# A change to a kernel

A Trainium2 kernel in raw Bass. Each change is traced through the code before it is run; then its result is given, and at the end why.

## The inputs

From the reference program:

~~~python
kernel_name = 'mk_audio_tower_d1_tok_aud1d512_r4_f5ffe8'
~~~

The reference program's inputs, by name, type and shape:

~~~text
x: float32 [64, 4000]
L0_attn_W_in: float32 [644, 128]
L0_attn_conv_w: float32 [384, 1, 4]
L0_attn_conv_b: float32 [384]
L0_attn_dt_bias: float32 [4]
L0_attn_A_log: float32 [4]
L0_attn_D: float32 [4]
L0_attn_norm_w: float32 [256]
L0_attn_W_out: float32 [128, 256]
L0_ffn_gate_w: float32 [128, 16]
L0_ffn_w1: float32 [16, 128, 512]
L0_ffn_b1: float32 [16, 512]
L0_ffn_w2: float32 [16, 512, 128]
L0_ffn_b2: float32 [16, 128]
L0_ffn_sw1: float32 [128, 512]
L0_ffn_sb1: float32 [512]
L0_ffn_sw2: float32 [512, 128]
L0_ffn_sb2: float32 [128]
~~~

## The kernel

This version passes the check below. Parts that the changes do not touch are left out, as marked.

~~~python
from contextlib import ExitStack
import numpy as np
import concourse.bass as bass
from concourse import mybir
F32 = mybir.dt.float32
F16 = mybir.dt.float16
BF16 = mybir.dt.bfloat16
I32 = mybir.dt.int32
U32 = mybir.dt.uint32
ALU = mybir.AluOpType
ACT = mybir.ActivationFunctionType
AX = mybir.AxisListType
B, S = 64, 33
HOP = 128
NBLK = S + 1
TOK = 3 * S
T = -(-B // 3)
PAIRS = T // 2
BANKS = -(-T // 4)
PAIR = 2 * TOK
NTOK = B * S
D, DIN, NST, NH, HD = 128, 256, 64, 4, 64
E, HID, HC = 16, 512, 4
CAP = NTOK // E
EPS = 1e-5
MAIN = 128
LEFT = CAP - MAIN
NL = E * LEFT
SLOTB = 16
SLOTA = -(-CAP // SLOTB)
ROW = D + E
GROUPS = 3
BIG = 4096.0
VALUE0 = T * TOK // 2
XCUT = ((0, 2), (2, 6), (6, 12), (12, 17), (17, 22))
NORM1 = ((0, 8), (8, 16), (16, T))
NORM2 = ((0, 12), (12, 16), (16, 20), (20, T))
N2_V = (8, 9, 16, 18, 20)
N2_A = (0, 1, 2, 3, 4, 5, 6, 7, 13, 14, 15, 17, 19, 21)
N2_P = (10, 11, 12)
DIGITS = 15
ABOVE = -280.5
ENOUGH = 8 * ABOVE + CAP - 0.5
SEGC = 15
SEGS = -(-T * NH // SEGC)
WORK = 7500
HALF = E // 2
AHEAD = 11
def program(nc, a):
    ctx = ExitStack()
    with ctx:
        def sb(name, shape, dt=F32):
            return ctx.enter_context(nc.sbuf_tensor(name, shape, dt))
        def sem(name):
            return ctx.enter_context(nc.semaphore(name))
# ... lines 56 to 62 left out
        rows = sb("rows", [TOK, 8])
        dt_bias, a_log = rows[:, 0:NH], rows[:, NH:2 * NH]
        tri = sb("tri", [TOK, TOK])
        seg = sb("seg", [TOK, TOK + S])
        later, upto = seg[:, 0:TOK], seg[:, TOK:TOK + S]
        ident = sb("ident", [128, 128])
        ones = sb("ones", [128, TOK])
        gate_w = sb("gate_w", [128, E])
        sw1 = sb("sw1", [128, HID])
        sw2 = sb("sw2", [128, HC, D])
        sb2 = sb("sb2", [TOK, D])
        biases = sb("biases", [128, HC + E * HC + E])
        sb1, b1, b2 = biases[:, 0:HC], biases[:, HC:HC + E * HC], biases[:, HC + E * HC:]
# ... lines 76 to 79 left out
        def const(n):
            nonlocal at
            at += n
            return consts[:, at - n:at]
        same_e = const(128)
        below = const(128)
        digits = const(4 * (DIGITS + 1))
        digit_i = const(5 * (DIGITS + 1)).bitcast(I32).rearrange("p (m k) -> p m k", k=5)
        iota16 = const(16)
        value = const(T)
        diag = const(HALF)
        earlier = const(NL)
        own_e = const(E)
        valid = const(1)
        invalid = const(1)
# ... lines 95 to 115 left out
        def carve(p, *shape):
            n = int(np.prod(shape))
            used[0] += n
            assert used[0] <= WORK
            ap = work[0:p, used[0] - n:used[0]]
            names = "abcd"[:len(shape)]
            if len(shape) == 1:
                return ap
            return ap.rearrange(f"p ({' '.join(names)}) -> p {' '.join(names)}", **dict(zip(names[1:], shape[1:])))
# ... lines 125 to 150 left out
        mx = sb("mx", [TOK, T])
        den = sb("den", [TOK, T])
        rden = sb("rden", [TOK, T])
        ex = sb("ex", [TOK, T, E])
        prob = sb("prob", [TOK, 8 * GROUPS, E])
        pse = sb("pse", [128, GROUPS, TOK])
# ... lines 157 to 164 left out
        same16 = sb("same16", [128, 128], F16)
        m6 = sb("m6", [128, 2, GROUPS, TOK])
        ge = sb("ge", [128, GROUPS, TOK])
        even = ge[:, :, :].bitcast(I32)
        signs = hits[:, 2, :, :]
        rank = sb("rank", [128, 2, GROUPS, TOK])
        tot = sb("tot", [128, 6])
        pre = sb("pre", [128, 6])
        off = sb("off", [128, 6])
        pos = sb("pos", [128, GROUPS, TOK])
        pos_i = sb("pos_i", [TOK, E, T], I32)
        pa_i = sb("pa_i", [TOK, E, T], I32)
        pb_i = sb("pb_i", [TOK, E, T], I32)
        pa_h = sb("pa_h", [TOK, E, T], F16)
        pb_h = sb("pb_h", [TOK, E, T], F16)
        iota_t = sb("iota_t", [TOK, SLOTB, T], F16)
        value16 = sb("value16", [TOK, T], F16)
        slide16 = sb("slide16", [128, 2 * MAIN], F16)
        ones16 = sb("ones16", [128, NL], F16)
        hotV = o[:, :, :].rearrange("p t c -> p (t c)")[:, 0:T * E * SLOTA // 2].bitcast(F16)\
            .rearrange("p (e n t) -> p e n t", e=E, n=SLOTA)
        hotA = xT[0:TOK, 1, 0:T * E * SLOTA // 2].bitcast(F16).rearrange("p (e n t) -> p e n t", e=E, n=SLOTA)
# ... lines 187 to 199 left out
        ps = ctx.enter_context(nc.psum_tensor("ps", [128, 8, 512], F32))
# ... lines 201 to 211 left out
        prep_v, prep_p, exp_a_ok = sem("prep_v"), sem("prep_p"), sem("exp_a_ok")
# ... lines 213 to 222 left out
        lg_mm, sm_v, sm_a, prob_ok, pT_mm, pT_sb, tab_st = (sem(n) for n in (
            "lg_mm", "sm_v", "sm_a", "prob_ok", "pT_mm", "pT_sb", "tab_st"))
        cmp_ok, sign_ok, even_ok, cnt_mm, srch_v, l1_mm, hid_ok, l2_mm, stg_ok = (sem(n) for n in (
            "cmp_ok", "sign_ok", "even_ok", "cnt_mm", "srch_v", "l1_mm", "hid_ok", "l2_mm", "stg_ok"))
        out_st = [sem("out_st0"), sem("out_st1")]
        tot_ok, off_mm, pos_ok, posT_mm, hot_ok, lst_mm = (sem(n) for n in (
            "tot_ok", "off_mm", "pos_ok", "posT_mm", "hot_ok", "lst_mm"))
        zero_ok, odd_st = sem("zero_ok"), sem("odd_st")
        added, joined = [sem("added0"), sem("added1")], sem("joined")
        hot_a = sem("hot_a")
        dg_ok, idx_mm, idx_ok, dgl_ok = sem("dg_ok"), sem("idx_mm"), sem("idx_ok"), sem("dgl_ok")
        left_idx_ok = sem("left_idx_ok")
        got_ld = [sem(f"got_ld{n}") for n in range(E + 1)]
        xe_mm, xe_sb, e1_mm, e1_ok, e2_mm, ye_ok, yt_mm, ys_ok = (sem(n) for n in (
            "xe_mm", "xe_sb", "e1_mm", "e1_ok", "e2_mm", "ye_ok", "yt_mm", "ys_ok"))
        yel_ok, left_ok, left_mm, dup_ok = sem("yel_ok"), sem("left_ok"), sem("left_mm"), sem("dup_ok")
        table_dram = nc.dram_tensor("table_dram", (T * TOK, ROW), F32).ap()
        out = a["out"]
        odd_dram = nc.dram_tensor("odd_dram", (NTOK, D), F32).ap()
        block = ctx.enter_context(nc.Block())
        def tile_of(ap, t, n=1):
            return ap[:, bass.ds(t * TOK, n * TOK)]
        def by_seq(ap):
            return ap.rearrange("p (s k) -> p s k", k=S)
        def pair(i):
            return not isinstance(i, int) or 0 <= i < PAIRS
        def steady(eng, block_):
            with eng.Fori(0, (PAIRS - 4) // 2) as r:
                for q in range(2):
                    block_(2 * r + (3 + q), (3 + q) % 2)
            for i in range(3 + 2 * ((PAIRS - 4) // 2), PAIRS + 2):
                block_(i, i % 2)
        def seg_part(c):
            return slice(c * SEGC, min((c + 1) * SEGC, T * NH))
        def seg_bank(c):
            return ps[0:TOK, (4, 7, 5)[c % 3], 0:S * (min((c + 1) * SEGC, T * NH) - c * SEGC)]
        def first_pair(i):
            return isinstance(i, int) and i == 0
        def last(i):
            return isinstance(i, int) and i == PAIRS - 1
        def ps_h(t, n=1):
            return psf[0:TOK, bass.ds(t * 128, n * 128)]
        XA, XB, BC = ps[:, 0, 0:PAIR], ps[:, 0, PAIR:2 * PAIR], ps[:, 1, 0:PAIR]
        Z = ps[:, 2, 0:2 * PAIR]
        G = ps[0:TOK, 3, 0:2 * TOK].rearrange("p (j k) -> p j k", j=2)
        Y = ps[:, 4:6, 0:PAIR]
        XR = ps[0:TOK, 6, :].rearrange("p (j c) -> p j c", j=2)
        O, O_last = (ps[0:TOK, b, 0:2 * (D + 1)].rearrange("p (j c) -> p j c", j=2) for b in (7, 5))
        @block.sync
        def _(sp):
            for dst, name, key in (
# ... lines 274 to 283 left out
                sp.dma_start(dst, a[name]).then_inc(ld[key], 16)
            sp.wait_ge(zero_ok, 1)
            sp.dma_start(odd_dram.rearrange("(p r) c -> p r c", r=B // 2),
                         zero[0:NTOK // (B // 2), :].unsqueeze(1).broadcast_to([NTOK // (B // 2), B // 2, D])).then_inc(odd_st, 16)
            sp.wait_ge(prob_ok, 2)
            sp.dma_start(table_dram.rearrange("(t p) c -> p t c", p=TOK), table[:, :, :]).then_inc(tab_st, 16)
# ... lines 290 to 298 left out
        def _(pe):
            def project(p):
                if pair(p) and pair(p - 1):
                    pe.wait_ge(taps, 3 * p)
                if pair(p):
                    pe.matmul(BC, w_in[:, 512:640], tile_of(uT, 2 * p, 2), start=True, stop=True).then_inc(bc_mm, 1)
                    for dst, c in ((XA, 256), (XB, 384)):
                        mm = pe.matmul(dst, w_in[:, c:c + 128], tile_of(uT, 2 * p, 2), start=True, stop=True)
                    mm.then_inc(x_mm, 1)
# ... lines 308 to 375 left out
            def turn_tiles(t0, t1):
                for t in range(t0, t1):
                    pe.wait_ge(ua_ok if t % 2 else u_ok, t // 2 + 1)
                    pe.transpose(psf[:, t * 128:t * 128 + TOK], u[:, t, 0:D], ident[0:TOK, 0:TOK]).then_inc(uT_mm, 1)
# ... lines 380 to 394 left out
            for c in range(SEGS):
# ... lines 396 to 398 left out
                pe.matmul(seg_bank(c), later, spread[:, seg_part(c), :].rearrange("p t n -> p (t n)"),
                          start=True, stop=True).then_inc(seg_mm, 1)
            pe.wait_ge(prep_v, 1)
            for i in range(3):
                block_mm(i, i % 2)
            steady(pe, block_mm)
            def l1(p):
                for c in range(HC):
                    mm = pe.matmul(ps[:, 2 * (p % 2) + c // 2, (c % 2) * PAIR:(c % 2 + 1) * PAIR],
                                   sw1[:, c * 128:(c + 1) * 128], tile_of(uT, 2 * p, 2), start=True, stop=True)
                mm.then_inc(l1_mm, 1)
            def l2(p):
                pe.wait_ge(hid_ok, p + 1)
                if p >= 2:
                    pe.wait_ge(stg_ok, p - 1)
                for j in range(2):
                    for c in range(HC):
                        mm = pe.matmul(ps[0:TOK, 4 + p % 2, j * D:(j + 1) * D], hid[:, p % 2, c, j * TOK:(j + 1) * TOK],
                                       sw2[:, c, :], start=(c == 0), stop=(c == HC - 1))
                mm.then_inc(l2_mm, 1)
# ... lines 419 to 422 left out
            def turn2(t0, t1):
                for t in range(t0, t1):
                    if t in N2_V:
                        pe.wait_ge(u2_ok, N2_V.index(t) + 1)
                    elif t in N2_A:
                        pe.wait_ge(u2a_ok, N2_A.index(t) + 1)
                    else:
                        pe.wait_ge(u2p_ok, N2_P.index(t) + 1)
                    if t == 20:
                        pe.wait_ge(o_sb, PAIRS)
                    pe.transpose(psf[:, t * 128:t * 128 + TOK], table[:, t, 0:D], ident[0:TOK, 0:TOK]).then_inc(u2T_mm, 1)
            def logits(t0, t1):
                for t in range(t0, t1):
                    pe.wait_ge(u2T_sb, t // 4 + 1)
                    mm = pe.matmul(ps[0:TOK, 6, t * E:(t + 1) * E], tile_of(uT, t), gate_w[:, :], start=True, stop=True)
                return mm
# ... lines 439 to 449 left out
            for g in range(GROUPS):
                mm = pe.transpose(ps[:, 7, g * TOK:(g + 1) * TOK],
                                  prob[:, 8 * g:8 * g + 8, :].rearrange("p t e -> p (t e)"), ident[0:TOK, 0:TOK])
            mm.then_inc(pT_mm, 1)
            l1(1)
            pe.wait_ge(ld["sw2"], 16)
            pe.wait_ge(prep_p, 9)
            pe.wait_ge(pT_sb, 1)
            for m in range(DIGITS):
                pe.wait_ge(cmp_ok, m + 1)
                pe.wait_ge(sign_ok, m + 1)
                pe.matmul(ps[:, 7, 0:3], same16[:, :], cnt[:, :], start=True, stop=True).then_inc(cnt_mm, 1)
                if m % 2:
                    l1(m // 2 + 2)
                else:
                    l2(m // 2)
            l1(9)
            pe.wait_ge(tot_ok, 1)
            pe.matmul(ps[:, 7, 0:6], same_e, pre[:, :], start=True, stop=False)
            pe.matmul(ps[:, 7, 0:6], below, tot[:, :], start=False, stop=True).then_inc(off_mm, 1)
            l2(8)
            pe.wait_ge(pos_ok, 1)
            for g in range(GROUPS):
                mm = pe.transpose(ps[0:TOK, 6, g * 128:(g + 1) * 128], pos[:, g, :], ident[:, :])
            mm.then_inc(posT_mm, 1)
            l1(10)
            l2(9)
            def index_column(k):
                pe.wait_ge(dg_ok, k + 1)
                for n in range(SLOTA - 1):
                    mm = pe.matmul(ps[:, 2 + k, 0:HALF], slide16[:, MAIN - SLOTB * n:2 * MAIN - SLOTB * n],
                                   dg[:, k, :, n], start=(n == 0), stop=(n == SLOTA - 2))
                mm.then_inc(idx_mm, 1)
            def left_columns():
                pe.wait_ge(dgl_ok, 2)
                pe.wait_ge(idx_ok, 1)
                rows_ = dgl[:, :, :, :].rearrange("p k e r -> p (k e r)")
                pe.matmul(ps[0:NL, 2, 16:17], rows_, ones16[:, 0:1], start=True, stop=True)
                pe.matmul(ps[0:NL, 2, 32:32 + NL], ones16[:, :], rows_, start=True, stop=True).then_inc(idx_mm, 1)
            for k in range(2):
                pe.wait_ge(hot_ok, k + 1)
                es = slice(HALF * k, HALF * (k + 1))
                for t in range(T):
                    mm = pe.matmul(ps[:, 6 + k, 0:HALF * SLOTA], hotB[:, es, :, t].rearrange("p e n -> p (e n)"),
                                   hotV[:, es, :, t].rearrange("p e n -> p (e n)"), start=(t == 0), stop=(t == T - 1))
                mm.then_inc(lst_mm, 1)
                if k:
                    left_columns()
                index_column(k)
            l2(10)
            pe.wait_ge(ld["w1"], 16)
            pe.wait_ge(ld["w2"], 16)
            def first_left():
                pe.wait_ge(got_ld[E], 16)
                pe.transpose(ps[:, 7, 0:NL], got[0:NL, E, 0:D], ident[0:NL, 0:NL]).then_inc(xe_mm, 1)
            def first(e):
                pe.wait_ge(got_ld[e], 16)
                if e:
                    pe.wait_ge(xe_sb, e)
                pe.transpose(ps[:, 7 - (e + 1) % 2, 128:256], got[:, e, 0:D], ident[:, :]).then_inc(xe_mm, 1)
            def layer1(e):
                pe.wait_ge(xe_sb, e + 2)
                if e >= 2:
                    pe.wait_ge(e1_ok, e - 1)
                elif e:
                    pe.wait_ge(dup_ok, 1)
                b = 2 * (e % 2)
                for c in range(HC):
                    mm = pe.matmul(ps[:, b + c // 2, (c % 2) * CAP:(c % 2 + 1) * CAP], w1[:, e, c * 128:(c + 1) * 128],
                                   xe[:, e, :], start=True, stop=True)
                mm.then_inc(e1_mm, 1)
            def layer2(e):
                pe.wait_ge(e1_ok, e + 1)
                if e >= 2:
                    pe.wait_ge(ys_ok, e - 1)
                for c in range(HC):
                    mm = pe.matmul(ps[:, 4 + e % 2, 0:CAP], w2[:, e, c * D:(c + 1) * D], hid[:, e % 2, c, 0:CAP],
                                   start=(c == 0), stop=(c == HC - 1))
                mm.then_inc(e2_mm, 1)
            def turn(e):
                pe.wait_ge(ye_ok, e + 1)
                if e >= 2:
                    pe.wait_ge(ys_ok, e - 1)
                pe.transpose(ps[:, 4 + e % 2, 256:384], ye[:, e, 0:MAIN], ident[:, :]).then_inc(yt_mm, 1)
            first_left()
            first(0)
# ... lines 536 to 546 left out
            pe.wait_ge(yel_ok, 1)
            pe.transpose(ps[0:NL, 6, 0:D], yel[:, :], ident[:, :]).then_inc(yt_mm, 1)
            pe.wait_ge(left_ok, 1)
            pe.matmul(ps[0:NL, 6, 256:256 + D], eqm[:, :], yl[:, 0, :], start=True, stop=True).then_inc(left_mm, 1)
        @block.scalar
        def _(act):
# ... lines 553 to 565 left out
            def swish_bc(p, q):
                if pair(p):
                    act.wait_ge(conv_ok, 2 * p + 1)
                    if pair(p - 2):
                        act.wait_ge(g_mm, p - 1)
                    act.activation(bs[:, q, :], conv[0:NST, 2, :], ACT.Silu)
                    act.activation(cs[:, q, :], conv[NST:2 * NST, 2, :], ACT.Silu).then_inc(bc_ok, 1)
            def swish_x(p, q):
                if pair(p):
                    act.wait_ge(conv_ok, 2 * p + 2)
                    if pair(p - 2):
                        act.wait_ge(y_mm, p - 1)
                    act.activation(xs2[:, q, :, :], conv[:, 0:2, :], ACT.Silu).then_inc(xs_ok, 1)
# ... lines 579 to 605 left out
            def keep_h(g):
                n = min(4, T - 4 * g)
                act.wait_ge(h_mm, 4 * g + n)
                act.activation(h[:, 4 * g:4 * g + n, :].rearrange("p t c -> p (t c)"), ps_h(4 * g, n), ACT.Copy)\
                   .then_inc(h_sb, 1)
            def normalise(t0, t1, src, dst, ok):
                for t in range(t0 + 1, t1, 2):
                    act.activation(dst[:, t, 0:D], src[:, t, :], ACT.Identity, scale=rstd[:, t:t + 1],
                                   bias=shift[:, t:t + 1]).then_inc(ok, 1)
            def keep_turned(g, turned, kept):
                n = min(4, T - 4 * g)
                act.wait_ge(turned, 4 * g + n)
                act.activation(tile_of(uT, 4 * g, n).rearrange("p (t c) -> p t c", t=n),
                               psf[:, g * 512:g * 512 + n * 128].rearrange("p (t c) -> p t c", t=n)[:, :, 0:TOK],
                               ACT.Copy).then_inc(kept, 1)
# ... lines 621 to 641 left out
            act.wait_ge(a_step, 1)
            act.activation(zs[:, 0, 0:1], ident[:, 0:1], ACT.Ln, bias=1.0).then_inc(a_step, 1)
            act.activation(exp_a[:, :], a_log, ACT.Exp).then_inc(exp_a_ok, 1)
            act.wait_ge(dtx_ok, 1)
            act.activation(dt_abs, dt_x, ACT.Abs).then_inc(a_step, 1)
            act.wait_ge(a_step, 3)
            act.activation(dt_exp, dt_abs, ACT.Exp, scale=-1.0).then_inc(a_step, 1)
            act.wait_ge(a_step, 4)
            act.activation(dt_log, dt_exp, ACT.Ln, bias=1.0).then_inc(log_ok, 1)
# ... lines 651 to 655 left out
            def norm2(tiles):
                for t in tiles:
                    act.wait_ge(shift_ok, 4 + sum(t >= t1 for _, t1 in NORM2))
                    act.activation(table[:, t, 0:D], h[:, t, :], ACT.Identity, scale=rstd[:, t:t + 1],
                                   bias=shift[:, t:t + 1]).then_inc(u2a_ok, 1)
# ... lines 661 to 673 left out
            keep_turned(2, u2T_mm, u2T_sb)
            keep_turned(3, u2T_mm, u2T_sb)
            norm2((17, 19, 21))
            keep_turned(4, u2T_mm, u2T_sb)
            keep_turned(5, u2T_mm, u2T_sb)
            act.wait_ge(sm_v, 1)
            act.activation(ex[:, :, :], prob[:, 0:T, :], ACT.Exp).then_inc(sm_a, 1)
            act.wait_ge(ld["biases"], 16)
            def gelu(p, part):
                act.wait_ge(l1_mm, p + 1)
                q = p % 2
                for c in part:
                    g_ = act.activation(hid[:, q, c, :], ps[:, 2 * q + c // 2, (c % 2) * PAIR:(c % 2 + 1) * PAIR],
                                        ACT.Gelu_apprx_tanh, bias=sb1[:, c:c + 1])
                if HC - 1 in part:
                    g_.then_inc(hid_ok, 1)
            act.activation(hid[:, 0, 0, 0:1], ident[:, 0:1], ACT.Gelu_apprx_tanh).then_inc(a_step, 1)
            act.wait_ge(a_step, 5)
            gelu(0, (0, 1, 2, 3))
            act.wait_ge(even_ok, 1)
            for m in range(DIGITS):
                act.wait_ge(srch_v, 4 * m + 1)
                with nc.allow_low_precision(reason="whole numbers up to 297"):
                    act.activation(signs, ge[:, :, :], ACT.Sign, bias=cand[:, 4:5].bitcast(F32),
                                   accum_out=cnt[:, 1:2]).then_inc(sign_ok, 1)
                gelu(m // 2 + 1, (0, 1) if m % 2 == 0 else (2, 3))
            gelu(8, (2, 3))
# ... lines 701 to 713 left out
        def _(pool):
            pool.memset(half_neg[:, :], -0.5).then_inc(p_step, 1)
            pool.memset(zero[:, :], 0.0).then_inc(zero_ok, 1)
            pool.memset(ones[:, :], 1.0).then_inc(prep_p, 1)
            pool.memset(share[:, :], 1.0 / DIN).then_inc(prep_p, 1)
            pool.memset(eps2[:, :], EPS).then_inc(prep_p, 1)
            pool.memset(prob[:, :, :], -1.0).then_inc(prep_p, 1)
            pool.memset(by_seq(tap1[:, :, :].rearrange("p c n -> p (c n)"))[:, :, 0:1], 0.0).then_inc(tap1_zero, 1)
            pool.wait_ge(p_step, 1)
            def root(k, t0, t1):
                pool.wait_ge(var_ok, k)
                pool.tensor_tensor(rstd[:, t0:t1], s_var[:, t0:t1], half_neg[:, t0:t1], ALU.pow).then_inc(pow_ok, 1)
                pool.wait_ge(mean_ok, k)
                pool.wait_ge(pow_ok, k)
                pool.tensor_tensor(shift[:, t0:t1], nmean[:, t0:t1], rstd[:, t0:t1], ALU.mult).then_inc(shift_ok, 1)
            def norm2(tiles):
                for t in tiles:
                    pool.tensor_scalar(table[:, t, 0:D], h[:, t, :], nmean[:, t:t + 1], rstd[:, t:t + 1],
                                       ALU.add, ALU.mult).then_inc(u2p_ok, 1)
# ... lines 733 to 743 left out
            def last_add(p, k):
                if pair(p):
                    cc = (slice(2, 3), slice(0, 2))[k]
                    pool.wait_ge(taps, 3 * p + (1, 3)[k])
                    if pair(p - 1):
                        pool.wait_ge((bc_ok, xs_ok)[k], p)
                    pool.tensor_tensor(conv[:, cc, :], taps3[:, cc, :], tap1[:, cc, :], ALU.add).then_inc(conv_ok, 1)
# ... lines 751 to 753 left out
            def scale_decays(p):
                if pair(p):
                    pool.wait_ge(seg_ok, min((8 * p + 7) // SEGC + 1, SEGS) if isinstance(p, int) else SEGS)
                    part = decays[:, bass.ds(2 * NH * p, 2 * NH), :]
                    pool.tensor_tensor(part, part, dt[:, bass.ds(2 * NH * p, 2 * NH)].unsqueeze(2)
                                       .broadcast_to([TOK, 2 * NH, S]), ALU.mult).then_inc(lm_ok, 1)
            def block_pool(i, q, part=None):
                scale_decays(i + 1)
# ... lines 762 to 779 left out
            scale_decays(0)
            pool.wait_ge(prep_p, 3)
            for i in range(3):
                block_pool(i, i % 2)
# ... lines 784 to 792 left out
            norm2((11, 12))
            root(6, *NORM2[2])
            root(7, *NORM2[3])
            pool.wait_ge(ld["consts"], 16)
            pool.tensor_copy(same16[:, :], same_e).then_inc(prep_p, 1)
            pool.tensor_copy(value16[:, :], value[0:TOK, :]).then_inc(prep_p, 1)
            pool.tensor_copy(iota_t[:, :, :], iota16[0:TOK, :].unsqueeze(2).broadcast_to([TOK, SLOTB, T])).then_inc(prep_p, 1)
            pool.tensor_copy(slide16[:, :], slide).then_inc(prep_p, 1)
            pool.memset(ones16[:, :], 1.0).then_inc(prep_p, 1)
            pool.wait_ge(u2_ok, len(N2_V))
            pool.wait_ge(u2a_ok, len(N2_A))
            pool.wait_ge(ld["sb2"], 16)
            pool.tensor_tensor(h[:, :, :], h[:, :, :], sb2[:, :].unsqueeze(1).broadcast_to([TOK, T, D]), ALU.add)\
                .then_inc(hb_ok, 1)
            pool.wait_ge(tab_st, 16)
            def fetch(e):
                pool.wait_ge(idx_ok, e // HALF + 1)
                pool.indirect_dma_start(got[:, e, :], None, table_dram, bass.IndirectOffsetOnAxis(idx[:, e:e + 1], 0))\
                    .then_inc(got_ld[e], 16)
# ... lines 812 to 818 left out
            pool.wait_ge(out_st[1], 16 * (PAIRS // 2))
            pool.wait_ge(odd_st, 16)
            for e in range(E):
                pool.wait_ge(ys_ok, e + 1)
# ... lines 823 to 838 left out
        def _(dve):
            done = [0]
            def chain(ins):
                done[0] += 1
                ins.then_inc(v_step, 1)
                dve.wait_ge(v_step, done[0])
            def earlier_taps(p):
                if pair(p):
                    for n in range(2, 4):
                        for k, c in enumerate((2, 0, 1)):
                            if n == 2:
                                dve.wait_ge(tap0_ok, 2 * p + 1 + (k > 0))
                            else:
                                dve.wait_ge(tap_v, 3 * p + k + 1)
                            dst, src = by_seq(taps3[:, c, :]), by_seq((XA, XB, BC)[c])
                            dve.scalar_tensor_tensor(dst[:, :, n:S], src[:, :, 0:S - n],
                                                     conv_w[:, 4 * c + 3 - n:4 * c + 4 - n], dst[:, :, n:S],
                                                     ALU.mult, ALU.add).then_inc(tap_v if n < 3 else taps, 1)
# ... lines 857 to 893 left out
            def variance(t0, t1):
                me, qe, mo, qo = (stats[:, t0:t1, k] for k in (1, 2, 4, 5))
                m_, s_, d_, q_, v_ = (ap[:, t0:t1] for ap in (nmean, s_sum, s_dif, s_sq, s_var))
                dve.tensor_tensor(d_, me, mo, ALU.subtract)
                dve.tensor_tensor(q_, qe, qo, ALU.add)
                chain(dve.tensor_tensor(s_, me, mo, ALU.add))
                dve.tensor_scalar(q_, q_, 1.0 / D, EPS, ALU.mult, ALU.add)
                dve.tensor_scalar(m_, s_, -0.5, None, ALU.mult).then_inc(mean_ok, 1)
                chain(dve.scalar_tensor_tensor(d_, d_, 0.25, d_, ALU.mult, ALU.mult))
                dve.tensor_tensor(v_, q_, d_, ALU.add).then_inc(var_ok, 1)
            def normalise(k, tiles, src, dst, ok):
                dve.wait_ge(pow_ok, k)
                dve.wait_ge(mean_ok, k)
                for t in tiles:
                    dve.tensor_scalar(dst[:, t, 0:D], src[:, t, :], nmean[:, t:t + 1], rstd[:, t:t + 1],
                                      ALU.add, ALU.mult).then_inc(ok, 1)
# ... lines 910 to 932 left out
            for c in range(SEGS):
                n = min((c + 1) * SEGC, T * NH) - c * SEGC
                dve.tensor_tensor(spread[:, seg_part(c), :], decay[:, seg_part(c)].unsqueeze(2).broadcast_to([TOK, n, S]),
                                  upto.unsqueeze(1).broadcast_to([TOK, n, S]), ALU.mult).then_inc(spread_ok, 1)
            earlier_taps(1)
            dve.wait_ge(ld["tri"], 16)
# ... lines 939 to 943 left out
            def variance2(t0, t1):
                dve.wait_ge(st2_ok, t1)
                variance(t0, t1)
# ... lines 947 to 955 left out
            normalise(7, (20,), h, table, u2_ok)
            dve.wait_ge(lg_mm, 1)
            dve.wait_ge(prep_p, 4)
            lg = ps[0:TOK, 6, 0:T * E].rearrange("p (t e) -> p t e", e=E)
            over_e = lambda ap: ap.unsqueeze(2).broadcast_to([TOK, T, E])
            chain(dve.tensor_reduce(mx[:, :], lg, AX.X, ALU.max))
            dve.tensor_tensor(prob[:, 0:T, :], lg, over_e(mx[:, :]), ALU.subtract).then_inc(sm_v, 1)
            dve.wait_ge(sm_a, 1)
            chain(dve.tensor_reduce(den[:, :], ex[:, :, :], AX.X, ALU.add))
            chain(dve.reciprocal(rden[:, :], den[:, :]))
            dve.wait_ge(sm_v, 1)
            chain(dve.tensor_tensor(prob[:, 0:T, :], ex[:, :, :], over_e(rden[:, :]), ALU.mult))
            dve.wait_ge(ld["consts"], 16)
            dve.tensor_scalar(prob[:, T - 1, :], prob[:, T - 1, :], valid[0:TOK, :], invalid[0:TOK, :],
                              ALU.mult, ALU.add).then_inc(prob_ok, 1)
            dve.tensor_copy(cand[:, :], digit_i[:, 0, :]).then_inc(srch_v, 1)
            dve.tensor_tensor(table[:, :, D:ROW], ex[:, :, :], over_e(rden[:, :]), ALU.mult).then_inc(prob_ok, 1)
            def add_rows(p):
                dve.wait_ge(l2_mm, p + 1)
                if p >= 2:
                    dve.wait_ge(out_st[p % 2], 16 * (p // 2))
                dve.tensor_tensor(stage[:, p % 2, :, :].rearrange("p j c -> p (j c)"), ps[0:TOK, 4 + p % 2, 0:2 * D],
                                  h[:, 2 * p:2 * p + 2, :].rearrange("p j c -> p (j c)"), ALU.add).then_inc(stg_ok, 1)
            dve.wait_ge(pT_mm, 1)
            dve.tensor_copy(pse[:, :, :].rearrange("p g n -> p (g n)"), ps[:, 7, 0:GROUPS * TOK]).then_inc(pT_sb, 1)
            dve.wait_ge(pT_sb, 1)
            dve.tensor_scalar(even, pse[:, :, :].bitcast(I32), -2, None, ALU.bitwise_and).then_inc(even_ok, 1)
            thr = cand[:, :].bitcast(F32)
            dve.wait_ge(srch_v, 1)
            for m in range(DIGITS):
# ... lines 986 to 996 left out
                dve.scalar_tensor_tensor(met[:, :], ps[:, 7, 0:3], ENOUGH,
                                         digits[:, 4 * m + 1:4 * m + 2].broadcast_to([128, 3]), ALU.is_ge, ALU.mult,
                                         accum_out=digit[:, :]).then_inc(srch_v, 1)
                dve.wait_ge(srch_v, 4 * m + 3)
                dve.tensor_copy(digit_bits[:, :], digit[:, :]).then_inc(srch_v, 1)
                dve.wait_ge(srch_v, 4 * m + 4)
                dve.tensor_tensor(cand[:, :], settled[:, :], digit_bits[:, 0:1].broadcast_to([128, 5]), ALU.bitwise_xor)\
                    .then_inc(srch_v, 1)
                dve.wait_ge(srch_v, 4 * m + 5)
            tau = thr
            dve.tensor_scalar(ge[:, :, :], pse[:, :, :], tau[:, 0:1], None, ALU.is_ge)
            chain(dve.tensor_scalar(m6[:, 1, :, :], pse[:, :, :], tau[:, 0:1], None, ALU.is_equal))
            chain(dve.tensor_tensor(m6[:, 0, :, :], ge[:, :, :], m6[:, 1, :, :], ALU.subtract))
            for k in range(2):
                for g in range(GROUPS):
                    sc_ = dve.tensor_tensor_scan(rank[:, k, g, :], ones[:, :], m6[:, k, g, :], 0.0, ALU.mult, ALU.add)
            chain(sc_)
            chain(dve.tensor_copy(tot[:, :], rank[:, :, :, TOK - 1].rearrange("p k g -> p (k g)")))
            chain(dve.tensor_tensor_scan(pre[:, :], ones[:, 0:6], tot[:, :], 0.0, ALU.mult, ALU.add))
            dve.tensor_tensor(pre[:, :], pre[:, :], tot[:, :], ALU.subtract).then_inc(tot_ok, 1)
            add_rows(7)
            dve.wait_ge(off_mm, 1)
            chain(dve.tensor_copy(off[:, :], ps[:, 7, 0:6]))
            for k in range(2):
                for g in range(GROUPS):
                    st_ = dve.scalar_tensor_tensor(rank[:, k, g, :], rank[:, k, g, :], off[:, 3 * k + g:3 * k + g + 1],
                                                   m6[:, k, g, :], ALU.add, ALU.mult)
            dve.tensor_scalar(ge[:, :, :], ge[:, :, :], -BIG, BIG - 1, ALU.mult, ALU.add)
            chain(st_)
            chain(dve.tensor_tensor(pos[:, :, :], rank[:, 0, :, :], rank[:, 1, :, :], ALU.add))
            dve.tensor_tensor(pos[:, :, :], pos[:, :, :], ge[:, :, :], ALU.add).then_inc(pos_ok, 1)
            add_rows(8)
            dve.wait_ge(posT_mm, 1)
            by_e = lambda ap: ap.rearrange("p (t e) -> p e t", e=E)
            chain(dve.tensor_copy(pos_i[:, :, :], by_e(ps[0:TOK, 6, 0:T * E])))
            dve.tensor_scalar(pa_i[:, :, :], pos_i[:, :, :], 4, None, ALU.logical_shift_right)
            chain(dve.tensor_scalar(pb_i[:, :, :], pos_i[:, :, :], SLOTB - 1, None, ALU.bitwise_and))
            dve.tensor_copy(pa_h[:, :, :], pa_i[:, :, :])
            chain(dve.tensor_copy(pb_h[:, :, :], pb_i[:, :, :]))
            dve.wait_ge(prep_p, 9)
            def hot_rows(k):
                es = slice(HALF * k, HALF * (k + 1))
                dve.tensor_tensor(hotA[:, es, :, :], pa_h[:, es, :].unsqueeze(2).broadcast_to([TOK, HALF, SLOTA, T]),
                                  iota_t[:, 0:SLOTA, :].unsqueeze(1).broadcast_to([TOK, HALF, SLOTA, T]), ALU.is_equal)\
                    .then_inc(hot_a, 1)
            def hot_columns(k):
                es = slice(HALF * k, HALF * (k + 1))
                dve.tensor_tensor(hotB[:, es, :, :], pb_h[:, es, :].unsqueeze(2).broadcast_to([TOK, HALF, SLOTB, T]),
                                  iota_t[:, :, :].unsqueeze(1).broadcast_to([TOK, HALF, SLOTB, T]), ALU.is_equal)
            def hot_values(k):
                es = slice(HALF * k, HALF * (k + 1))
                dve.wait_ge(hot_a, k + 1)
                dve.tensor_tensor(hotV[:, es, :, :].rearrange("p e n t -> p (e n) t"),
                                  hotA[:, es, :, :].rearrange("p e n t -> p (e n) t"),
                                  value16[:, :].unsqueeze(1).broadcast_to([TOK, HALF * SLOTA, T]), ALU.mult)\
                    .then_inc(hot_ok, 1)
            def own_blocks(k):
                dve.wait_ge(lst_mm, k + 1)
                dve.tensor_tensor(dg[:, k, :, :], ps[:, 6 + k, 0:HALF * SLOTA].rearrange("p (e n) -> p e n", e=HALF),
                                  diag.unsqueeze(2).broadcast_to([128, HALF, SLOTA]), ALU.mult).then_inc(dg_ok, 1)
            def left_values(k):
                dve.wait_ge(dg_ok, k + 1)
                dve.tensor_tensor(dgl[:, k, :, :], dg[:, k, :, SLOTA - 1:SLOTA].broadcast_to([128, HALF, LEFT]),
                                  left_b.unsqueeze(1).broadcast_to([128, HALF, LEFT]), ALU.mult).then_inc(dgl_ok, 1)
            def half_index(k):
                dve.wait_ge(idx_mm, 2 * k + 1)
                dve.tensor_scalar(idx[:, HALF * k:HALF * (k + 1)], ps[:, 2 + k, 0:HALF], float(VALUE0), None,
                                  ALU.add).then_inc(idx_ok, 1)
            hot_rows(0)
            hot_columns(0)
            hot_values(0)
            hot_rows(1)
            hot_columns(1)
            hot_values(1)
            own_blocks(0)
            add_rows(9)
            half_index(0)
            left_values(0)
            own_blocks(1)
            left_values(1)
            dve.wait_ge(idx_mm, 2)
            dve.tensor_scalar(idx_l[:, :], ps[0:NL, 2, 16:17], float(VALUE0), None, ALU.add).then_inc(left_idx_ok, 1)
            half_index(1)
            dve.tensor_scalar(idx_lf[:, :], ps[0:NL, 2, 16:17], float(VALUE0), None, ALU.add)
            chain(dve.tensor_scalar(idx_rowf[:, :], ps[0:NL, 2, 32:32 + NL], float(VALUE0), None, ALU.add))
# ... lines 1082 to 1088 left out
            def take_left():
                dve.wait_ge(xe_mm, 1)
                dve.tensor_copy(xe[:, :, MAIN:CAP], ps[:, 7, 0:NL].rearrange("p (e r) -> p e r", e=E)).then_inc(xe_sb, 1)
            def take(e):
                dve.wait_ge(xe_mm, e + 2)
                dve.tensor_copy(xe[:, e, 0:MAIN], ps[:, 7 - (e + 1) % 2, 128:256]).then_inc(xe_sb, 1)
            def bias2(e):
                dve.wait_ge(e2_mm, e + 1)
                dve.tensor_scalar(ye[:, e, :], ps[:, 4 + e % 2, 0:CAP], b2[:, e:e + 1], None, ALU.add).then_inc(ye_ok, 1)
            def scale(e):
                dve.wait_ge(yt_mm, e + 1)
                if e >= 4:
                    dve.wait_ge(added[e % 2], 16 * (e // 2 - 1))
                dve.tensor_scalar(ys[:, e % 4, :], ps[:, 4 + e % 2, 256:384], got[:, e, D + e:D + e + 1], None,
                                  ALU.mult).then_inc(ys_ok, 1)
# ... lines 1104 to 1124 left out
def constants():
# ... lines 1126 to 1133 left out
    below = same & (q[:, None] // E < q[None, :] // E)
# ... lines 1135 to 1137 left out
    parts = [
        same, below,
        np.tile([k * 4.0 ** (DIGITS - 1 - m) if m < DIGITS else 0.0 for m in range(DIGITS + 1) for k in range(4)], (128, 1)),
        np.tile(np.array(patterns, np.uint32).view(np.float32).reshape(1, -1), (128, 1)),
        np.tile(np.arange(16.0), (128, 1)),
# ... lines 1143 to 1157 left out
def layout(i):
# ... lines 1159 to 1165 left out
    return {
# ... lines 1167 to 1169 left out
        "rows": np.tile(np.concatenate([i["L0_attn_dt_bias"], i["L0_attn_A_log"]]), (TOK, 1)),
# ... lines 1171 to 1174 left out
        "sb2": np.tile(i["L0_ffn_sb2"], (TOK, 1)),
# ... lines 1176 to 1180 left out
def kernel(**inputs):
    import concourse.bacc as bacc
    from concourse.bass_utils import run_bass_kernel_spmd
    nc = bacc.Bacc("TRN2", target_bir_lowering=False, num_devices=1)
    arrays = layout({k: np.asarray(v) for k, v in inputs.items()}) | constants()
    arrays = {k: np.ascontiguousarray(v) for k, v in arrays.items()}
    aps = {k: nc.dram_tensor("in_" + k, v.shape, F32, kind="ExternalInput").ap() for k, v in arrays.items()}
    aps["out"] = nc.dram_tensor("out_rows", (NTOK + NL, D), F32, kind="ExternalOutput").ap()
    program(nc, aps)
    r = run_bass_kernel_spmd(nc, [{"in_" + k: v for k, v in arrays.items()}], core_ids=[0])
    return r.results[0]["out_rows"][:NTOK].reshape(B, S, D)
~~~

## The check

Each version is built for the chip and then run in the instruction-level simulator with its race detector on. The run must end, and the outputs must be finite and agree with the reference within bounds. A version can fail by a data race, a semaphore race, a deadlock, NaN or inf, wrong values, a read of memory that it has not written, or a refusal by the build. The simulator fills memory that was never written with NaN and refuses most reads of bytes that still belong to an earlier tile.

## Change 1, to the kernel above

~~~diff
--- before.py
+++ after.py
@@ -30,7 +30,10 @@
 SLOTA = -(-CAP // SLOTB)
 ROW = D + E
 GROUPS = 3
-BIG = 4096.0
+ROWS = T // GROUPS
+assert T == GROUPS * ROWS + 1 and ROWS == 7
+ROUND = 1.5 * 2.0 ** 27
+MID = SLOTB / 2 - 0.5
 VALUE0 = T * TOK // 2
 XCUT = ((0, 2), (2, 6), (6, 12), (12, 17), (17, 22))
 NORM1 = ((0, 8), (8, 16), (16, T))
@@ -66,7 +69,7 @@
         seg = sb("seg", [TOK, TOK + S])
         later, upto = seg[:, 0:TOK], seg[:, TOK:TOK + S]
         ident = sb("ident", [128, 128])
-        ones = sb("ones", [128, TOK])
+        ones = sb("ones", [128, GROUPS * TOK])
         gate_w = sb("gate_w", [128, E])
         sw1 = sb("sw1", [128, HID])
         sw2 = sb("sw2", [128, HC, D])
@@ -168,16 +171,13 @@
         even = ge[:, :, :].bitcast(I32)
         signs = hits[:, 2, :, :]
         rank = sb("rank", [128, 2, GROUPS, TOK])
-        tot = sb("tot", [128, 6])
-        pre = sb("pre", [128, 6])
-        off = sb("off", [128, 6])
-        pos = sb("pos", [128, GROUPS, TOK])
-        pos_i = sb("pos_i", [TOK, E, T], I32)
-        pa_i = sb("pa_i", [TOK, E, T], I32)
-        pb_i = sb("pb_i", [TOK, E, T], I32)
+        tot = sb("tot", [128, 2])
+        off = sb("off", [128, 2])
+        pos = sb("pos", [128, 2, GROUPS, TOK])
         pa_h = sb("pa_h", [TOK, E, T], F16)
         pb_h = sb("pb_h", [TOK, E, T], F16)
-        iota_t = sb("iota_t", [TOK, SLOTB, T], F16)
+        iota_a = sb("iota_a", [TOK, SLOTA, T], F16)
+        iota_b = sb("iota_b", [TOK, SLOTB, T], F16)
         value16 = sb("value16", [TOK, T], F16)
         slide16 = sb("slide16", [128, 2 * MAIN], F16)
         ones16 = sb("ones16", [128, NL], F16)
@@ -227,7 +227,7 @@
         out_st = [sem("out_st0"), sem("out_st1")]
         tot_ok, off_mm, pos_ok, posT_mm, hot_ok, lst_mm = (sem(n) for n in (
             "tot_ok", "off_mm", "pos_ok", "posT_mm", "hot_ok", "lst_mm"))
-        zero_ok, odd_st = sem("zero_ok"), sem("odd_st")
+        zero_ok, odd_st, rank_ok, last_ok = (sem(n) for n in ("zero_ok", "odd_st", "rank_ok", "last_ok"))
         added, joined = [sem("added0"), sem("added1")], sem("joined")
         hot_a = sem("hot_a")
         dg_ok, idx_mm, idx_ok, dgl_ok = sem("dg_ok"), sem("idx_mm"), sem("idx_ok"), sem("dgl_ok")
@@ -453,7 +453,7 @@
             mm.then_inc(pT_mm, 1)
             l1(1)
             pe.wait_ge(ld["sw2"], 16)
-            pe.wait_ge(prep_p, 9)
+            pe.wait_ge(prep_p, 10)
             pe.wait_ge(pT_sb, 1)
             for m in range(DIGITS):
                 pe.wait_ge(cmp_ok, m + 1)
@@ -463,19 +463,22 @@
                     l1(m // 2 + 2)
                 else:
                     l2(m // 2)
+            pe.wait_ge(tot_ok, 1)
+            pe.matmul(ps[:, 7, 0:2], below, tot[:, :], start=True, stop=False)
+            pe.matmul(ps[:, 7, 1:2], same_e, tot[:, 0:1], start=False, stop=True).then_inc(off_mm, 1)
             l1(9)
-            pe.wait_ge(tot_ok, 1)
-            pe.matmul(ps[:, 7, 0:6], same_e, pre[:, :], start=True, stop=False)
-            pe.matmul(ps[:, 7, 0:6], below, tot[:, :], start=False, stop=True).then_inc(off_mm, 1)
+            posT = ps[0:TOK, 6, 0:8 * GROUPS * E].rearrange("p (j g e) -> p g j e", g=GROUPS, e=E)
+            for k in range(2):
+                pe.wait_ge(pos_ok, k + 1)
+                for g in range(GROUPS):
+                    mm = pe.matmul(posT[:, g, :, :], pos[:, k, g, :], ident[:, :].rearrange("p (j e) -> p j e", e=E),
+                                   start=(k + g == 0), stop=(k == 1 and g == GROUPS - 1))
+            mm.then_inc(posT_mm, 1)
             l2(8)
-            pe.wait_ge(pos_ok, 1)
-            for g in range(GROUPS):
-                mm = pe.transpose(ps[0:TOK, 6, g * 128:(g + 1) * 128], pos[:, g, :], ident[:, :])
-            mm.then_inc(posT_mm, 1)
             l1(10)
-            l2(9)
             def index_column(k):
                 pe.wait_ge(dg_ok, k + 1)
+                pe.wait_ge(hid_ok, 10)
                 for n in range(SLOTA - 1):
                     mm = pe.matmul(ps[:, 2 + k, 0:HALF], slide16[:, MAIN - SLOTB * n:2 * MAIN - SLOTB * n],
                                    dg[:, k, :, n], start=(n == 0), stop=(n == SLOTA - 2))
@@ -496,6 +499,8 @@
                 if k:
                     left_columns()
                 index_column(k)
+                if k == 0:
+                    l2(9)
             l2(10)
             pe.wait_ge(ld["w1"], 16)
             pe.wait_ge(ld["w2"], 16)
@@ -677,7 +682,7 @@
             keep_turned(4, u2T_mm, u2T_sb)
             keep_turned(5, u2T_mm, u2T_sb)
             act.wait_ge(sm_v, 1)
-            act.activation(ex[:, :, :], prob[:, 0:T, :], ACT.Exp).then_inc(sm_a, 1)
+            act.activation(ex[:, :, :], ex[:, :, :], ACT.Exp).then_inc(sm_a, 1)
             act.wait_ge(ld["biases"], 16)
             def gelu(p, part):
                 act.wait_ge(l1_mm, p + 1)
@@ -796,7 +801,10 @@
             pool.wait_ge(ld["consts"], 16)
             pool.tensor_copy(same16[:, :], same_e).then_inc(prep_p, 1)
             pool.tensor_copy(value16[:, :], value[0:TOK, :]).then_inc(prep_p, 1)
-            pool.tensor_copy(iota_t[:, :, :], iota16[0:TOK, :].unsqueeze(2).broadcast_to([TOK, SLOTB, T])).then_inc(prep_p, 1)
+            pool.tensor_scalar(iota_a[:, :, :], iota16[0:TOK, 0:SLOTA].unsqueeze(2).broadcast_to([TOK, SLOTA, T]), float(SLOTB),
+                               float(SLOTB), ALU.mult, ALU.add).then_inc(prep_p, 1)
+            pool.tensor_scalar(iota_b[:, :, :], iota16[0:TOK, :].unsqueeze(2).broadcast_to([TOK, SLOTB, T]), -MID, None,
+                               ALU.add).then_inc(prep_p, 1)
             pool.tensor_copy(slide16[:, :], slide).then_inc(prep_p, 1)
             pool.memset(ones16[:, :], 1.0).then_inc(prep_p, 1)
             pool.wait_ge(u2_ok, len(N2_V))
@@ -959,14 +967,18 @@
             lg = ps[0:TOK, 6, 0:T * E].rearrange("p (t e) -> p t e", e=E)
             over_e = lambda ap: ap.unsqueeze(2).broadcast_to([TOK, T, E])
             chain(dve.tensor_reduce(mx[:, :], lg, AX.X, ALU.max))
-            dve.tensor_tensor(prob[:, 0:T, :], lg, over_e(mx[:, :]), ALU.subtract).then_inc(sm_v, 1)
+            dve.tensor_tensor(ex[:, :, :], lg, over_e(mx[:, :]), ALU.subtract).then_inc(sm_v, 1)
             dve.wait_ge(sm_a, 1)
             chain(dve.tensor_reduce(den[:, :], ex[:, :, :], AX.X, ALU.add))
             chain(dve.reciprocal(rden[:, :], den[:, :]))
-            dve.wait_ge(sm_v, 1)
-            chain(dve.tensor_tensor(prob[:, 0:T, :], ex[:, :, :], over_e(rden[:, :]), ALU.mult))
             dve.wait_ge(ld["consts"], 16)
-            dve.tensor_scalar(prob[:, T - 1, :], prob[:, T - 1, :], valid[0:TOK, :], invalid[0:TOK, :],
+            dve.tensor_tensor(den[:, T - 1:T], rden[:, T - 1:T], valid[0:TOK, :], ALU.mult).then_inc(last_ok, 1)
+            by_row = lambda ap: ap.rearrange("p (j g) e -> p j g e", g=GROUPS)
+            dve.tensor_tensor(prob[:, :, :].rearrange("p (g j) e -> p j g e", g=GROUPS)[:, 0:ROWS, :, :],
+                              by_row(ex[:, 0:GROUPS * ROWS, :]),
+                              by_row(over_e(rden[:, :])[:, 0:GROUPS * ROWS, :]), ALU.mult)
+            dve.wait_ge(last_ok, 1)
+            dve.tensor_scalar(prob[:, ROWS, :], ex[:, T - 1, :], den[:, T - 1:T], invalid[0:TOK, :],
                               ALU.mult, ALU.add).then_inc(prob_ok, 1)
             dve.tensor_copy(cand[:, :], digit_i[:, 0, :]).then_inc(srch_v, 1)
             dve.tensor_tensor(table[:, :, D:ROW], ex[:, :, :], over_e(rden[:, :]), ALU.mult).then_inc(prob_ok, 1)
@@ -1004,45 +1016,34 @@
                     .then_inc(srch_v, 1)
                 dve.wait_ge(srch_v, 4 * m + 5)
             tau = thr
-            dve.tensor_scalar(ge[:, :, :], pse[:, :, :], tau[:, 0:1], None, ALU.is_ge)
-            chain(dve.tensor_scalar(m6[:, 1, :, :], pse[:, :, :], tau[:, 0:1], None, ALU.is_equal))
-            chain(dve.tensor_tensor(m6[:, 0, :, :], ge[:, :, :], m6[:, 1, :, :], ALU.subtract))
+            for k, op in enumerate((ALU.is_gt, ALU.is_equal)):
+                tl = dve.tensor_scalar(m6[:, k, :, :], pse[:, :, :], tau[:, 0:1], 0.0, op, ALU.add,
+                                       accum_out=tot[:, k:k + 1])
+            tl.then_inc(tot_ok, 1)
+            add_rows(7)
+            flat = lambda ap: ap.rearrange("p g n -> p (g n)")
+            dve.wait_ge(off_mm, 1)
+            chain(dve.tensor_scalar(off[:, :], ps[:, 7, 0:2], MID, None, ALU.add))
             for k in range(2):
-                for g in range(GROUPS):
-                    sc_ = dve.tensor_tensor_scan(rank[:, k, g, :], ones[:, :], m6[:, k, g, :], 0.0, ALU.mult, ALU.add)
-            chain(sc_)
-            chain(dve.tensor_copy(tot[:, :], rank[:, :, :, TOK - 1].rearrange("p k g -> p (k g)")))
-            chain(dve.tensor_tensor_scan(pre[:, :], ones[:, 0:6], tot[:, :], 0.0, ALU.mult, ALU.add))
-            dve.tensor_tensor(pre[:, :], pre[:, :], tot[:, :], ALU.subtract).then_inc(tot_ok, 1)
-            add_rows(7)
-            dve.wait_ge(off_mm, 1)
-            chain(dve.tensor_copy(off[:, :], ps[:, 7, 0:6]))
+                dve.tensor_tensor_scan(flat(rank[:, k, :, :]), ones[:, :], flat(m6[:, k, :, :]), off[:, k:k + 1],
+                                       ALU.mult, ALU.add).then_inc(rank_ok, 1)
             for k in range(2):
-                for g in range(GROUPS):
-                    st_ = dve.scalar_tensor_tensor(rank[:, k, g, :], rank[:, k, g, :], off[:, 3 * k + g:3 * k + g + 1],
-                                                   m6[:, k, g, :], ALU.add, ALU.mult)
-            dve.tensor_scalar(ge[:, :, :], ge[:, :, :], -BIG, BIG - 1, ALU.mult, ALU.add)
-            chain(st_)
-            chain(dve.tensor_tensor(pos[:, :, :], rank[:, 0, :, :], rank[:, 1, :, :], ALU.add))
-            dve.tensor_tensor(pos[:, :, :], pos[:, :, :], ge[:, :, :], ALU.add).then_inc(pos_ok, 1)
-            add_rows(8)
+                dve.wait_ge(rank_ok, k + 1)
+                dve.tensor_tensor(pos[:, k, :, :], rank[:, k, :, :], m6[:, k, :, :], ALU.mult).then_inc(pos_ok, 1)
             dve.wait_ge(posT_mm, 1)
-            by_e = lambda ap: ap.rearrange("p (t e) -> p e t", e=E)
-            chain(dve.tensor_copy(pos_i[:, :, :], by_e(ps[0:TOK, 6, 0:T * E])))
-            dve.tensor_scalar(pa_i[:, :, :], pos_i[:, :, :], 4, None, ALU.logical_shift_right)
-            chain(dve.tensor_scalar(pb_i[:, :, :], pos_i[:, :, :], SLOTB - 1, None, ALU.bitwise_and))
-            dve.tensor_copy(pa_h[:, :, :], pa_i[:, :, :])
-            chain(dve.tensor_copy(pb_h[:, :, :], pb_i[:, :, :]))
-            dve.wait_ge(prep_p, 9)
+            by_e = ps[0:TOK, 6, 0:T * E].rearrange("p (t e) -> p e t", e=E)
+            chain(dve.tensor_scalar(pa_h[:, :, :], by_e, ROUND, ROUND, ALU.add, ALU.subtract))
+            chain(dve.tensor_tensor(pb_h[:, :, :], by_e, pa_h[:, :, :], ALU.subtract))
+            dve.wait_ge(prep_p, 10)
             def hot_rows(k):
                 es = slice(HALF * k, HALF * (k + 1))
                 dve.tensor_tensor(hotA[:, es, :, :], pa_h[:, es, :].unsqueeze(2).broadcast_to([TOK, HALF, SLOTA, T]),
-                                  iota_t[:, 0:SLOTA, :].unsqueeze(1).broadcast_to([TOK, HALF, SLOTA, T]), ALU.is_equal)\
+                                  iota_a[:, :, :].unsqueeze(1).broadcast_to([TOK, HALF, SLOTA, T]), ALU.is_equal)\
                     .then_inc(hot_a, 1)
             def hot_columns(k):
                 es = slice(HALF * k, HALF * (k + 1))
                 dve.tensor_tensor(hotB[:, es, :, :], pb_h[:, es, :].unsqueeze(2).broadcast_to([TOK, HALF, SLOTB, T]),
-                                  iota_t[:, :, :].unsqueeze(1).broadcast_to([TOK, HALF, SLOTB, T]), ALU.is_equal)
+                                  iota_b[:, :, :].unsqueeze(1).broadcast_to([TOK, HALF, SLOTB, T]), ALU.is_equal)
             def hot_values(k):
                 es = slice(HALF * k, HALF * (k + 1))
                 dve.wait_ge(hot_a, k + 1)
@@ -1065,13 +1066,14 @@
             hot_rows(0)
             hot_columns(0)
             hot_values(0)
+            add_rows(8)
             hot_rows(1)
             hot_columns(1)
             hot_values(1)
             own_blocks(0)
-            add_rows(9)
             half_index(0)
             left_values(0)
+            add_rows(9)
             own_blocks(1)
             left_values(1)
             dve.wait_ge(idx_mm, 2)
~~~

### Trace

1. Hunks in order.
 - Constants: BIG goes; ROWS = 7, ROUND = 1.5·2^27 and MID = 7.5 arrive.
 - `ones` widens from 99 to 297 columns.
 - `tot`, `off` become [128,2] and `pos` [128,2,3,99]; `pre`, `pos_i`, `pa_i`, `pb_i` go; `iota_t` splits into `iota_a` and `iota_b`.
 - Semaphores `rank_ok`, `last_ok` are added.
 - PE: `prep_p` 9→10; offset matmuls (bank 7) precede l1(9); position matmuls accumulate in bank 6; l2(9) moves after index_column(0); a `hid_ok` 10 wait is added.
 - ACT: Exp in place on `ex`.
 - Pool: two iota instructions for one.
 - DVE: softmax through `ex`, permuted `prob`, fused compare and count, 297-long scans, rounding digits, add_rows(8) and (9) moved.

2. Constants and space. T = 22 = 3·7+1, so the assert holds. CAP = 132, SLOTA = 9. Space per partition: `ones` +792 B, `pos` +1188 B, `iota_a` +396 B; three I32 tiles of 1408 B each leave, along with the smaller ones. The net is a reduction.

3. `prep_p`. Pool increments: ones 1, share 2, eps2 3, prob 4, same16 5, value16 6, iota_a 7, iota_b 8, slide16 9, ones16 10. DVE's `wait_ge(prep_p, 4)` still covers `ones` and `prob`. Both former waits of 9 are now 10, so `ones16` and `slide16` are covered for PE and both iotas for DVE. All increments come from one queue.

4. Softmax. DVE writes `ex`, `sm_v` = 1; ACT waits for 1, rewrites `ex`, `sm_a` = 1; DVE waits for it. The dropped `sm_v` wait guarded DVE's overwrite of its own first write of `prob`, which now goes to `ex`. `den[:, T-1]` is overwritten only after the chained reciprocal has read `den`. Its read as a pointer scalar is a same-engine read after write, which the Trainium skill (VectorE, on DRAIN) calls unsafe without a semaphore; `dve.wait_ge(last_ok, 1)` stands there. For invalid rows ex·0 + `invalid` equals the old prob·0 + `invalid`; for valid rows ex·rden is unchanged.

5. Does the permuted `prob` fill every slot? Slot 8g+j takes tile 3j+g for j = 0..6: j=0 gives slots 0, 8, 16 from tiles 0, 1, 2; j=3 gives slots 3, 11, 19 from tiles 9, 10, 11; j=6 gives slots 6, 14, 22 from tiles 18, 19, 20. Tile 21 goes to slot 7 = ROWS. Slots 15 and 23 keep -1 from Pool. The operands have three free dimensions, as the hot-matrix ones do. Partition j·16+e after the transpose still carries expert e in `q % E`, so the per-expert counts do not depend on the permutation.

6. Counts. `is_gt` and `is_equal` with op1 add of 0.0 and `accum_out` give m6 unchanged and the row sums in F32. The increment sits on the second instruction, and the Trainium skill (PSUM page, on sequencers) calls VectorE's queue strict FIFO, which speaks of issue. Is the first sum visible to PE? DVE is an in-order pipeline, and the retained code uses a last-instruction increment over several outputs (`chain(st_)` formerly, `variance`'s `s_` chain still covering `d_` and `q_`). The remaining exposure is the first accumulator write, which precedes the whole second 297-element instruction; no reversal is visible.

7. Offsets. The start matmul gives columns 0 and 1 below·tot; the second adds same_e·tot[:,0] to column 1 alone. Column 1 has its bit set, so it accumulates. Column 0 is not in the stop instruction; the Trainium skill (PSUM) says `last_mm` has no observable effect and synchronised partial reads are allowed. DVE's earlier bank 7 read for digit 14 precedes `tot_ok`, hence this write. `below` compares q//E = j, and the scan runs g then token inside j, so rank order is tile 3j+g, token: the natural order that the old code produced.

8. Scan. State is ones·state + m6 from off+7.5; `off` is chained, `ones` is 297 wide and written entire. A member with zero-based position n gets n+8.5, and multiplying by m6 zeroes the others. `rank_ok` 1 and 2 guard each product's read.

9. Position matmuls. out[:, g] addresses j·48+g·16+e = t·16+e with t = 3j+g; last j=7, g=0 ends at 351 = T·E−1. Only k=0, g=0 has start. Does g=1 accumulate old logits? The start clears the bank's bits over all four quadrants of 99 partitions, so g=1 and g=2 at k=0 find clear bits and overwrite, and k=1 adds. Moving [128,8,16] and output [99,8,16] agree. `pos_ok` is 1 then 2; DVE writes pos[:,1] while PE reads pos[:,0], which are different bytes. The old bank 6 data was consumed before `prob_ok`.

10. Rounding. At 2^27..2^28 the fp32 spacing is 16, and DVE computes in fp32. n=0: 8.5→16, remainder −7.5. n=15: 23.5→16, remainder 7.5. n=16: 24.5→32. n=131: 139.5→144, remainder −4.5. iota_a is 16..144 and iota_b is −7.5..7.5: n=131 matches index 8 and 3, which is 131. A tie needs a multiple of 8 and the halves exclude it. Zeros give pa=0 and match no row. All values are exact in F16. The PSUM operand is one per instruction and is a read; `pa_h` is chained before its use.

11. Do l1/l2 keep their buffers? l2(7), at m=14, waits `hid_ok` 8, so l1(9) may reuse banks 2,3. l2(8) still precedes l1(10), which protects hid[0] from gelu(10); its `hid_ok` 9 frees banks 0,1. index_column(0) writes bank 2, which gelu(9) read: `hid_ok` 10 now stands in index_column itself, and left_columns follows the k=0 trip. l2(9) writes bank 5 after `stg_ok` 8, from add_rows(7).

12. Could the new order lock? PE gives off_mm, l1(9), posT, l2(8), l1(10), lst 0. DVE's add_rows(8) needs l2_mm 9, issued after posT with no DVE dependence beyond `stg_ok` 7. own_blocks(0) gives dg_ok 1; index_column(0) gives idx_mm 1; half_index(0) proceeds; l2(9) gives l2_mm 10; add_rows(9) proceeds; PE waits hot_ok 2, already given; lst_mm 2 feeds own_blocks(1), then dgl_ok 2 and idx_ok 1 release left_columns. l2(10) needs stg_ok 9, from add_rows(8). No cycle. ACT's gelu(9) and SP's stores are in left-out lines, but their relative order had to satisfy the same l1_mm 10 and stg order earlier.

13. Bank clashes: during the DVE read of bank 7 for `off`, PE works in banks 2,3 and 6; during add_rows(8) (bank 4) PE is in banks 0,1 or 6; during half_index(0) (bank 2) PE is in bank 5 or 7, and its next use of bank 2 waits for `idx_ok` 1. Left-out lines may use the widened `ones`; nothing printed shows such a use.

14. Weighing. No fault followed from a step. The riskiest access is the single-start accumulation in bank 6 over stale logits, closed by `start=(k + g == 0)` clearing the whole bank first. Smaller risks are the split stop of the offset group and unseen uses of `ones`. The forecast is that the version passes.

Verdict before the run: it passes the check (chance of passing: 82 in 100).

### Result

The version passed the check. It also gave the right result on a Trainium2 chip.

## Why change 1 passed

A near version failed with a data race:

~~~text
PsumBankConflict: PSUM bank conflict (core 0): PE WRITE(ps) and the earlier Activation READ(ps) both use PSUM bank 2, partitions 0-31, and nothing orders them: the earlier instruction is Activation instruction #252 and engine PE is only synchronized with Activation instructions through #250.
Prior Instruction I-1697 : ACT Activation out=[dt.float32@work_set+4206:[[7500, 128], [1, 198]]] in=[dt.float32@ps_set+1222:[[4096, 128], [1, 198]], dt.float32@biases_set+1:[[84, 128], [1, 1]], 1, 0] func=ActivationFunctionType.Gelu_apprx_tanh 
[cut]
~~~

From that version to this one:

~~~diff
--- before.py
+++ after.py
@@ -479,4 +479,5 @@
             def index_column(k):
                 pe.wait_ge(dg_ok, k + 1)
+                pe.wait_ge(hid_ok, 10)
                 for n in range(SLOTA - 1):
                     mm = pe.matmul(ps[:, 2 + k, 0:HALF], slide16[:, MAIN - SLOTB * n:2 * MAIN - SLOTB * n],
~~~

The place most exposed is PSUM bank 2 between `gelu(9)` and `index_column(0)`. `l1(9)` puts its layer-1 result in banks 2 and 3, and `gelu(9)` reads them. Before the change, `l2(9)` stood ahead of `index_column(0)`, and its `pe.wait_ge(hid_ok, p + 1)` made PE wait for `hid_ok` 10. The change moves `l2(9)` behind `index_column(0)`. Without a substitute, PE's last such wait is `hid_ok` 9 in `l2(8)`, which covers only `gelu(8)`. `pe.wait_ge(hid_ok, 10)` inside `index_column` restores the order.

The near version lacks only that line. Its message fits: the Activation input is at 1222 = 2·512 + 198 with bias column 1, which is chunk c = 1 of an odd-p gelu, in bank 2. That is instruction #252, while PE is synchronized only through #250, likely the last chunk of `gelu(8)`. The message does not print the PE instruction; it is likely the matmul of `index_column(0)` into `ps[:, 2 + k, 0:HALF]`.

The deciding rule comes from the message and from the Trainium skill's PSUM page: two engines on one bank and quadrant must be ordered, whatever the columns. The page measures such a collision as an error on trn2; the near version on a chip is not run.

The trace in hindsight. Step 11 decided it: it names bank 2, `gelu(9)` and the `hid_ok` 10 wait. Step 13 is false where it says that during the `off` read "PE works in banks 2,3 and 6". The first write to bank 6 waits for `pos_ok` 1, which DVE gives only after the chained `off`, so only banks 2 and 3 are possible; the clash is absent either way. Step 12 leaves the new `hid_ok` 10 wait out of its cycle walk; `l1(9)` stands before it on PE, and the pass shows no deadlock. Steps 11 to 13 lean on left-out lines for `gelu(9)` and for other uses of `ones`. Step 6's doubt over the first accumulator write raised no race in the checker, and the chip gave the right result.

To carry over. When a matmul group that carried a semaphore wait is moved later on PE, check which PSUM banks the instructions now ahead of it write, and whether another wait still covers the last reader of each bank.
